# A change to a kernel

A Trainium2 kernel in raw Bass. Each change is traced through the code before it is run; then its result is given, and at the end why.

## The inputs

From the reference program:

~~~python
kernel_name = 'mk_gnn_preln_d4_gnn_r64_31b297'
~~~

The reference program's inputs, by name, type and shape:

~~~text
x: float32 [50000, 128]
src: int32 [12500]
dst: int32 [12500]
edge_type_100: int32 [12500]
L0_gnn_Ws: float32 [3, 128, 128]
L0_gnn_att_src: float32 [3, 128]
L0_gnn_att_dst: float32 [3, 128]
L0_gnn_bias: float32 [3, 128]
L1_gnn_basis_weights: float32 [4, 128, 128]
L1_gnn_coefficients: float32 [100, 4]
L1_gnn_loop_weight: float32 [128, 128]
L2_gnn_W_src: float32 [128, 128]
L2_gnn_attn_src: float32 [8, 16]
L2_gnn_attn_dst: float32 [8, 16]
L2_gnn_bias: float32 [128]
L3_gnn_W_neigh: float32 [128, 128]
L3_gnn_b_neigh: float32 [128]
L3_gnn_W_edge: float32 [128, 256]
L3_gnn_b_edge: float32 [128]
L3_gnn_W_lin: float32 [128, 256]
L3_gnn_b_lin: float32 [128]
~~~

## The kernel

This version passes the check below. Parts that the changes do not touch are left out, as marked.

~~~python
import concourse.bass as bass
from concourse import mybir
from contextlib import ExitStack, contextmanager
from itertools import count
F32 = mybir.dt.float32
I32 = mybir.dt.int32
U8 = mybir.dt.uint8
ALU = mybir.AluOpType
ACT = mybir.ActivationFunctionType
AX = mybir.AxisListType
N = 50000
C = 128
E = 12500
P = 128
BIG = 1.0e30
LN_EPS = 1e-5
# ... lines 17 to 21 left out
class Phase(ExitStack):
    def __init__(self, nc):
        super().__init__()
        self.nc, self.semaphores = nc, []
    def semaphore(self, name):
        self.semaphores.append(self.nc.alloc_semaphore(name))
        return self.semaphores[-1]
# ... lines 29 to 36 left out
class Affine:
    def __init__(self, register, a, b, first=1):
        self.register, self.a, self.b, self.first = register, a, b, first
# ... lines 40 to 63 left out
def stream(eng, *steps):
    deepest = max(lag for _, lag in steps)
    assert deepest <= GE
    with eng.register(f"stream_round_{next(REGISTERS)}") as own:
        def turn(n, round_=None):
            for step, lag in steps:
                if round_ is not None:
                    step(Affine(round_, GE, n - lag, 2), (n - lag) % GE)
                elif 0 <= n - lag < BLOCKS:
                    step(n - lag, (n - lag) % GE)
# ... lines 74 to 81 left out
T = 100
EP = T * P
J = 4
# ... lines 85 to 87 left out
NODES = 50048
# ... lines 89 to 97 left out
    sb = lambda n, s, d=F32: ctx.enter_context(nc.sbuf_tensor("k_" + n, s, d))
# ... lines 99 to 113 left out
    sb = lambda n, s, d=F32: ctx.enter_context(nc.sbuf_tensor("f_" + n, s, d))
# ... lines 115 to 119 left out
        "found": sb("found", [P, T, WORDS], I32),
# ... lines 121 to 135 left out
def keys(nc, w, k, f, t, ins):
    with phase(nc) as ctx:
        sb = lambda n, s, d=F32: ctx.enter_context(nc.sbuf_tensor("q_" + n, s, d))
        sem = lambda n: ctx.semaphore("q_" + n)
# ... lines 140 to 193 left out
        def _(eng):
# ... lines 195 to 202 left out
            rows = lambda x: x.rearrange("o (t p) -> (o t) p", p=P)
            eng.dma_start(rows(t["dst_row"]), RF[:, 0, :]).then_inc(s_pad, 16)
            eng.dma_start(rows(t["src_row"]), RF[:, 1, :]).then_inc(s_pad, 16)
            eng.dma_start(rows(t["type_row"]), RF[:, 2, :]).then_inc(s_pad, 16)
            eng.dma_start(t["dst_pad"][1:EP + 1, :].rearrange("(t p) o -> t (p o)", p=P), RF[:, 0, :]).then_inc(s_pad, 16)
            with nc.allow_non_contiguous_dma(reason="two words"):
                eng.dma_start(t["dst_pad"][0:EP + 2:EP + 1, :], ENDS[:, :]).then_inc(s_pad, 16)
            eng.wait_ge(s_pad, 80)
            eng.dma_start(PN[:, 0, :], t["dst_pad"][0:EP, :].rearrange("(t p) o -> t (p o)", p=P)).then_inc(s_pn, 16)
            eng.dma_start(PN[:, 1, :], t["dst_pad"][2:EP + 2, :].rearrange("(t p) o -> t (p o)", p=P)).then_inc(s_pn, 16)
# ... lines 213 to 227 left out
        def _(eng):
# ... lines 229 to 240 left out
            for c in range(T):
                eng.indirect_dma_start(out=t["maps"], out_offset=bass.IndirectOffsetOnAxis(ap=M1[:, c:c + 1], axis=0),
                                       in_=ID[:, c:c + 1], in_offset=None, bounds_check=NODES * WORDS - 1, oob_is_err=False).then_inc(s_map1, 16)
# ... lines 244 to 271 left out
        def _(eng):
            n = [0]
            def done(ins_):
                n[0] += 1
                ins_.then_inc(s_v, 1)
# ... lines 277 to 352 left out
            STEPS = 5
            def block_of(b, buf, loads):
# ... lines 355 to 357 left out
                rows = lambda x: x.rearrange("p (j q) -> p j q", j=J)
                v.tensor_tensor(EQ[:, :, :], rows(SB_[:, buf, :]), cols(k["src_col"])[:, :, None].to_broadcast([P, J, P]), ALU.is_equal).then_inc(s_loop, 1)
                v.tensor_scalar(OH[:, 0, :], TB[:, buf, :], RELF[:, 0:1], None, ALU.is_equal).then_inc(s_oh, 1)
                eng.wait_ge(s_loop, b * STEPS + 1)
                v.tensor_tensor(EQ[:, :, :], EQ[:, :, :], UPPER[:, None, :].to_broadcast([P, J, P]), ALU.mult).then_inc(s_loop, 1)
                eng.wait_ge(s_loop, b * STEPS + 2)
                v.tensor_reduce(DUP[:, :], EQ[:, :, :], AX.X, ALU.max).then_inc(s_loop, 1)
                eng.wait_ge(s_loop, b * STEPS + 3)
# ... lines 366 to 369 left out
                eng.wait_ge(s_loop, (b + 1) * STEPS)
# ... lines 371 to 379 left out
def rows_found(nc, k, f):
    with phase(nc) as ctx:
        sb = lambda n, s, d=F32: ctx.enter_context(nc.sbuf_tensor("n_" + n, s, d))
        OWNER, OWN, TMP, TMQ = (sb(n, [P, T]) for n in "owner own tmp tmq".split())
        s_v = ctx.semaphore("n_v")
        block = ctx.enter_context(nc.Block())
        @block.vector
        def _(eng):
            v = nc.vector
            n = [0]
            def done(ins_):
                n[0] += 1
                ins_.then_inc(s_v, 1)
                eng.wait_ge(s_v, n[0])
            done(v.tensor_copy(k["map_ix"][:, :], f["found"][:, :, 0]))
            done(v.tensor_copy(OWNER[:, :], f["found"][:, :, 1]))
            for j in range(1, J):
                done(v.tensor_copy(TMP[:, :], f["found"][:, :, 1 + j]))
# ... lines 398 to 405 left out
UNITS = 98
RING = 14
SHORT = 7
class Ticks:
    def __init__(self, ctx, name, first, units=UNITS):
        self.sem, self.first, self.last = ctx.semaphore(name), first, first + units
# ... lines 412 to 414 left out
class Tick:
    def __init__(self, number_, slot, turn, now=None, following=None):
        self.number, self.slot, self.turn, self.now, self.following = number_, slot, turn, now, following
# ... lines 418 to 442 left out
def local_chain(nc, x, out, w, f, t):
# ... lines 444 to 446 left out
    INVERT = 1
# ... lines 448 to 450 left out
    BACK, LAYER = 7, (None, 11, 15, 19)
    AHEAD = 5
    INVERTS = UNITS + STATS[3]
# ... lines 454 to 458 left out
    with phase(nc) as ctx:
        sb = lambda n, s, d=F32: ctx.enter_context(nc.sbuf_tensor("a_" + n, s, d))
        XA, XB = sb("xa", [P, RING, W]), sb("xb", [P, RING, W])
        NR = [sb(f"nr{k}", [P, 2, W]) for k in range(LNS)]
# ... lines 463 to 471 left out
        s_stats = ticks("stats", 0, INVERTS)
        s_diff, s_square, s_var, s_rstd, s_shift = (ticks(n, INVERT, INVERTS) for n in "diff square var rstd shift".split())
# ... lines 474 to 483 left out
        sem = lambda n: ctx.semaphore("a_" + n)
# ... lines 485 to 494 left out
        def _(eng):
            def load(slot, row):
# ... lines 497 to 505 left out
            def turn(s):
                u = s + AHEAD
                if u < UNITS:
                    if u >= RING:
                        eng.wait_ge(s_state[0].sem, u - RING + BACK + 1)
                    load(u % RING, row_of(u))
                u = s - LAYER[3]
                if u >= 0:
                    eng.wait_ge(s_state[3].sem, s + 1)
                    if u == UNITS - 1:
                        eng.wait_ge(stored[(u - 1) % RING], (UNITS - 2) // RING * 16 + 16)
                    store(u % RING, row_of(u))
# ... lines 518 to 531 left out
            for s in range(UNITS - RING, END):
                turn(s)
# ... lines 534 to 540 left out
        def _(eng):
# ... lines 542 to 548 left out
            def index(T):
                if isinstance(T.turn, int):
                    column = 0
                else:
                    column = (T.turn - 2) * PER
                    eng.wait_ge(s_put[GROUPS - 1], (T.turn - 1) * 32)
# ... lines 555 to 558 left out
            def stats(T, k, rows):
                for j in range(J):
                    last = v.bn_stats(ST[:, T.at(0, 2), k * J + j, :], rows[:, cols(j)])
                return last
            def round_(T, k):
                T.done(eng, s_squashed[k])
                h = HT[0][:, T.at(ROUND[k], SHORT), :]
                v.tensor_tensor(h, PS[ROUND_BANK[k]][:, :], h, ALU.add).then_inc(s_grown[k].sem, 1)
            def body(T):
                z = T.at(0, SHORT)
# ... lines 569 to 571 left out
                if T.holds(NORM[3]):
                    T.done_before(eng, s_shift)
                    T.done_before(eng, s_turned[3])
                    for j in range(1, J):
                        n = 3 * J + j
                        last = v.tensor_scalar(NR[3][:, T.at(NORM[3], 2), cols(j)], normed_rows(T, 3)[:, cols(j)],
                                               RS[:, T.at(1, SHORT), n:n + 1], NM[:, T.at(1, SHORT), n:n + 1], ALU.mult, ALU.add)
                    last.then_inc(s_normed_dve.sem, 1)
                if inverts:
                    before = ST[:, T.at(1, 2), :, :]
                    T.done_before(eng, s_stats)
                    v.tensor_tensor(DF[:, z, :], before[:, :, 1], before[:, :, 4], ALU.subtract)
                    v.tensor_tensor(SM[:, z, :], before[:, :, 1], before[:, :, 4], ALU.add)
                    v.scalar_tensor_tensor(QS[:, z, :], before[:, :, 2], LN_EPS * C, before[:, :, 5], ALU.add, ALU.add).then_inc(s_diff.sem, 1)
                last = None
                if T.holds(STATS[0]):
                    eng.wait_ge(loaded[T.at(0, RING)], T.turn * 16 + 16)
                    last = stats(T, 0, XA[:, T.at(0, RING), :])
# ... lines 590 to 600 left out
                if T.holds(BACK):
                    T.done(eng, s_back)
                    if isinstance(T.turn, int):
# ... lines 604 to 606 left out
                    else:
                        eng.wait_ge(stored[T.at(BACK, RING)], (T.turn - (T.slot < BACK)) * 16)
# ... lines 609 to 611 left out
                if T.holds(LAYER[1]):
                    T.done(eng, s_layer[1])
                    rows = XB[:, T.at(LAYER[1], RING), :]
                    v.scalar_tensor_tensor(rows, PS[LAYER_BANK[1]][:, :], 0.0, rows, ALU.max, ALU.add).then_inc(s_state[1].sem, 1)
                if T.holds(STATS[1]):
                    T.done(eng, s_state[0])
                    last = stats(T, 1, XB[:, T.at(STATS[1], RING), :])
                for k in (2, 3):
                    if T.holds(LAYER[k]):
                        T.done(eng, s_layer[k])
                        rows = XB[:, T.at(LAYER[k], RING), :]
                        v.tensor_tensor(rows, PS[LAYER_BANK[k]][:, :], rows, ALU.add).then_inc(s_state[k].sem, 1)
                    if T.holds(STATS[k]):
                        T.done(eng, s_state[k - 1])
                        last = stats(T, k, XB[:, T.at(STATS[k], RING), :])
                if last is not None:
                    last.then_inc(s_stats.sem, 1)
            run_ticks(eng, body, END)
        @block.gpsimd
        def _(eng):
            for s in (s_rstd, s_shift):
# ... lines 633 to 635 left out
            def own(c):
                if c // J:
                    eng.wait_ge(s_owner[c % J], 16 * (c // J))
                eng.indirect_dma_start(out=t["maps"], out_offset=bass.IndirectOffsetOnAxis(ap=f["own_at"][:, c:c + 1], axis=0),
                                       in_=f["number"][:, c:c + 1], in_offset=None, bounds_check=NODES * WORDS - 1,
                                       oob_is_err=False).then_inc(s_owner[c % J], 16)
            def end_rows(T, n):
                group = n // (2 * WIDE)
                c, side = n // 2, n % 2
                if n == 0:
                    eng.wait_ge(s_index, T.turn - 1)
                if n % (2 * WIDE) == 0:
                    eng.wait_ge(s_put[group], (T.turn - 1) * 32)
                    carry_waits(eng, w)
                eng.indirect_dma_start(out=GX[:, side, c, :], out_offset=None, in_=x,
                                       in_offset=bass.IndirectOffsetOnAxis(ap=GI[:, side, c:c + 1], axis=0),
                                       bounds_check=N - 1, oob_is_err=False).then_inc(s_got[group], 16)
            def body(T):
                z = T.at(0, SHORT)
                if T.holds(INVERT, INVERTS):
# ... lines 656 to 658 left out
                    nc.gpsimd.tensor_tensor(NM[:, z, :], NS[:, z, :], RS[:, z, :], ALU.mult).then_inc(s_shift.sem, 1)
# ... lines 660 to 669 left out
        def _(eng):
            for s in (*s_normed, *s_relu, *s_squashed):
                s.stand(eng)
            def norm(T, k):
                if not T.holds(NORM[k]):
                    return
                T.done_before(eng, s_shift)
                T.done_before(eng, s_turned[k])
                for j in range(J if k < 3 else 1):
                    n = k * J + j
                    last = nc.scalar.activation(NR[k][:, T.at(NORM[k], 2), cols(j)], normed_rows(T, k)[:, cols(j)], ACT.Identity,
                                                bias=NM[:, T.at(1, SHORT), n:n + 1], scale=RS[:, T.at(1, SHORT), n:n + 1])
                last.then_inc(s_normed[k].sem, 1)
            def relu(T, k):
# ... lines 684 to 686 left out
                nc.scalar.activation(HT[k][:, T.at(TURN[k], 2 if k else SHORT), :], PS[TURN_BANK[k]][:, :], ACT.Relu).then_inc(s_relu[k].sem, 1)
# ... lines 688 to 707 left out
        def _(eng):
# ... lines 709 to 724 left out
            def turn(T, k):
                if not T.holds(TURN[k]):
                    return
                T.done_before(eng, s_normed[k])
                if k == 3:
                    T.done_before(eng, s_normed_dve)
                free(T, *USES[k])
                for j in range(J):
                    last = nc.tensor.transpose(PS[TURN_BANK[k]][:, cols(j)], NR[k][:, T.at(TURN[k], 2), cols(j)], w["ident"][:, :])
                last.then_inc(s_turned[k].sem, 1)
            def round_(T, k):
# ... lines 736 to 739 left out
                nc.tensor.matmul(PS[ROUND_BANK[k]][:, :], w["aug0"][:, k, 0:C], HT[0][:, T.at(ROUND[k], SHORT), :],
                                 start=True, stop=True).then_inc(s_product[k].sem, 1)
            def back(T):
# ... lines 743 to 746 left out
                for j in range(J):
                    last = nc.tensor.transpose(PS[BACK_BANK][:, cols(j)], HT[0][:, T.at(BACK, SHORT), cols(j)], w["ident"][:, :])
# ... lines 749 to 760 left out
            def body(T):
                turn(T, 0)
                round_(T, 0)
                turn(T, 1)
# ... lines 765 to 767 left out
                turn(T, 2)
                layer(T, 1, w["loop"][:, :])
                turn(T, 3)
# ... lines 771 to 773 left out
def setup(nc, w, ins):
    with phase(nc) as ctx:
        sb = lambda n, s: ctx.enter_context(nc.sbuf_tensor(n, s, F32))
        sem = lambda n: ctx.semaphore(n)
# ... lines 778 to 819 left out
        def _(eng):
            nc.gpsimd.memset(w["ident"][:, :], 0.0).then_inc(s_pool, 1)
            nc.gpsimd.memset(w["ones"][:, :], 1.0).then_inc(s_pool, 1)
            nc.gpsimd.memset(w["ln_eps"][:, :], LN_EPS).then_inc(s_pool, 1)
# ... lines 824 to 854 left out
def alloc_weights(nc, ctx):
    sb = lambda n, s: ctx.enter_context(nc.sbuf_tensor("w_" + n, s, F32))
    w = {
        "carrier": ctx.enter_context(nc.semaphore("carrier")),
# ... lines 859 to 873 left out
class Norms:
    def __init__(self, nc, ctx, name, w):
        sb = lambda x, s: ctx.enter_context(nc.sbuf_tensor(name + x, s, F32))
        sem = lambda x: ctx.semaphore(name + x)
        self.nc, self.w = nc, w
        self.stats, self.moments = sb("_st", [P, GE, 2 * J, 6]), sb("_mv", [P, GE, 2 * J, 2])
        self.var_eps, self.rstd, self.shift = (sb(n, [P, GE, 2 * J]) for n in ("_ve", "_rs", "_sh"))
        self.s_stats, self.s_moments = sem("_stats"), sem("_moments")
        self.s_var_eps, self.s_rstd, self.s_shift = sem("_var_eps"), sem("_rstd"), sem("_shift")
        self.s_normed = [sem("_normed_src"), sem("_normed_dst")]
    def take(self, eng, rows, b, g):
        for n in range(2 * J):
            self.nc.vector.bn_stats(self.stats[:, g, n, :], rows[:, n // J, n % J, :]).then_inc(self.s_stats, 1)
        wait(eng, self.s_stats, (b + 1) * (2 * J))
        carry_waits(eng, self.w)
        for n in range(2 * J):
            self.nc.vector.bn_aggr(self.moments[:, g, n, :], self.stats[:, g, n, :]).then_inc(self.s_moments, 1)
    def invert(self, eng, b, g):
        wait(eng, self.s_moments, (b + 1) * (2 * J))
        self.nc.gpsimd.tensor_tensor(self.var_eps[:, g, :], self.moments[:, g, :, 1], self.w["ln_eps"][:, :], ALU.add).then_inc(self.s_var_eps, 1)
        wait(eng, self.s_var_eps, b + 1)
        self.nc.gpsimd.tensor_tensor(self.rstd[:, g, :], self.var_eps[:, g, :], self.w["neg_half"][:, :], ALU.pow).then_inc(self.s_rstd, 1)
    def shifts(self, eng, b, g):
        wait(eng, self.s_rstd, b + 1)
        carry_waits(eng, self.w)
        self.nc.vector.scalar_tensor_tensor(self.shift[:, g, :], self.moments[:, g, :, 0], -1.0, self.rstd[:, g, :],
                                            ALU.mult, ALU.mult).then_inc(self.s_shift, 1)
    def apply(self, eng, out, rows, side, b, g):
        wait(eng, self.s_rstd, b + 1)
        for j in range(J):
            n = side * J + j
            self.nc.vector.tensor_scalar(out[:, j, :], rows[:, j, :], self.moments[:, g, n, 0:1], self.rstd[:, g, n:n + 1],
                                         ALU.subtract, ALU.mult).then_inc(self.s_normed[side], 1)
    def apply_scalar(self, eng, out, rows, side, b, g):
        wait(eng, self.s_shift, b + 1)
        carry_waits(eng, self.w)
        for j in range(J):
            n = side * J + j
            self.nc.scalar.activation(out[:, j, :], rows[:, j, :], ACT.Identity, bias=self.shift[:, g, n:n + 1],
                                      scale=self.rstd[:, g, n:n + 1]).then_inc(self.s_normed[side], 1)
class Ends:
    def __init__(self, nc, ctx, name, w, k, t, src_table, dst_table, overlay):
        sem = lambda x: ctx.semaphore(name + x)
        self.nc, self.w, self.k, self.t, self.overlay = nc, w, k, t, overlay
        self.src_table, self.dst_table = src_table, dst_table
        self.A = ctx.enter_context(nc.sbuf_tensor(name + "_state", [P, GE, 2, J, C], F32))
        self.IX = ctx.enter_context(nc.sbuf_tensor(name + "_ix", [P, GE, J], I32))
        self.s_index = sem("_index")
        self.s_load = [sem(f"_load{g}") for g in range(GE)]
        self.s_over = [sem(f"_over{g}") for g in range(GE)]
    def load(self, eng, b, g):
        eng.dma_start(self.A[:, g, SRC, :, :], block_rows(self.t[self.src_table], b)).then_inc(self.s_load[g], 16)
        eng.dma_start(self.A[:, g, DST, :, :], block_rows(self.t[self.dst_table], b)).then_inc(self.s_load[g], 16)
    def index(self, eng, b, g):
        wait(eng, self.s_over[g], (b // GE) * (16 * J))
        carry_waits(eng, self.w)
        self.nc.vector.tensor_scalar(self.IX[:, g, :], tiles_of(self.k["map_ix"], b), 0.0, None, ALU.add).then_inc(self.s_index, 1)
    def gather(self, eng, b, g):
        wait(eng, self.s_index, b + 1)
        wait(eng, self.s_load[g], (b // GE + 1) * 32)
        carry_waits(eng, self.w)
        for j in range(J):
            eng.indirect_dma_start(out=self.A[:, g, SRC, j, :], out_offset=None, in_=self.t[self.dst_table],
                                   in_offset=bass.IndirectOffsetOnAxis(ap=self.IX[:, g, j:j + 1], axis=0),
                                   bounds_check=EP - 1, oob_is_err=False).then_inc(self.s_over[g], 16)
    def there(self, eng, b, g, sides=(SRC, DST)):
        if self.overlay and SRC in sides:
            wait(eng, self.s_over[g], (b // GE + 1) * (16 * J))
        wait(eng, self.s_load[g], (b // GE + 1) * 32)
class Moments:
    STEPS = 12
    def __init__(self, nc, ctx, name, w, ring, n):
        sb = lambda x, s, d=F32: ctx.enter_context(nc.sbuf_tensor(name + x, s, d))
        sem = lambda x: ctx.semaphore(name + x)
        self.nc, self.w, self.ring, self.n = nc, w, ring, n
        self.stats, self.moments = sb("_st", [P, ring, n, 6]), sb("_mv", [P, ring, n, 2])
        self.var_eps, self.half, self.square, self.rstd, self.shift = (sb(x, [P, ring, n]) for x in ("_ve", "_hf", "_sq", "_rs", "_sh"))
        self.s_stats, self.s_moments, self.s_newton, self.s_shift = sem("_stats"), sem("_moments"), sem("_newton"), sem("_shift")
    def newton(self, eng, b, step):
        v, g = self.nc.vector, b % self.ring
        ve, half, square, y = self.var_eps[:, g, :], self.half[:, g, :], self.square[:, g, :], self.rstd[:, g, :]
        if step == 0:
            eng.wait_ge(self.s_moments, b + 1)
            v.tensor_scalar(ve, self.moments[:, g, :, 1], LN_EPS, None, ALU.add).then_inc(self.s_newton, 1)
            return
        eng.wait_ge(self.s_newton, b * (self.STEPS - 1) + step)
        if step == 1:
            v.tensor_scalar(half, ve, -0.5, None, ALU.mult)
            v.tensor_scalar(y.bitcast(I32), ve.bitcast(I32), -0.5, 1597463007.0, ALU.mult, ALU.add).then_inc(self.s_newton, 1)
        elif step == self.STEPS - 1:
            v.scalar_tensor_tensor(self.shift[:, g, :], self.moments[:, g, :, 0], -1.0, y, ALU.mult, ALU.mult).then_inc(self.s_shift, 1)
        elif step % 3 == 2:
            v.tensor_tensor(square, y, y, ALU.mult).then_inc(self.s_newton, 1)
        elif step % 3 == 0:
            v.tensor_tensor(square, square, half, ALU.mult).then_inc(self.s_newton, 1)
        else:
            v.scalar_tensor_tensor(y, square, 1.5, y, ALU.add, ALU.mult).then_inc(self.s_newton, 1)
    def turn(self, eng, rows, b, last):
        v = self.nc.vector
        step = 0
        for n in range(self.n):
            if b <= last:
                ins_ = v.bn_stats(self.stats[:, b % self.ring, n, :], rows(n))
                if n == self.n - 1:
                    ins_.then_inc(self.s_stats, 1)
            if b and step < self.STEPS:
                self.newton(eng, b - 1, step)
                step += 1
        if b <= last:
            eng.wait_ge(self.s_stats, b + 1)
        for n in range(self.n):
            if b <= last:
                ins_ = v.bn_aggr(self.moments[:, b % self.ring, n, :], self.stats[:, b % self.ring, n, :])
                if n == self.n - 1:
                    ins_.then_inc(self.s_moments, 1)
            if n % 2 and b and step < self.STEPS:
                self.newton(eng, b - 1, step)
                step += 1
        assert not b or step == self.STEPS
def project(nc, w, k, t, r, heads, rhs, bias_row, kind, plus_x, keep):
    CW = C + 2 * heads
    first, normed = kind == "first", kind == "normed"
    sigmoid, norm, overlay = not normed, kind != "plain", not first
    RING, SHORT = 7, 3
    with phase(nc) as ctx:
        pre = f"p{r}_"
        sb = lambda n, s, d=F32: ctx.enter_context(nc.sbuf_tensor(pre + n, s, d))
        sem = lambda n: ctx.semaphore(pre + n)
        tables = ("xs", "xd") if first else (f"s{r}", f"d{r}")
        A = sb("a", [P, RING, 2, J, C])
        HT = sb("ht", [P, SHORT, 2, J * C])
        NR = HT[:, :, :, :].rearrange("p g s (j c) -> p g s j c", j=J)
        UP = sb("up", [P, SHORT, J, C]) if sigmoid else None
        XS = sb("xs", [P, SHORT, J, C]) if plus_x else None
        BR = sb("bias", [P, CW])
        mo = Moments(nc, ctx, pre + "mo", w, SHORT, 2 * J) if norm else None
        PT = [[ctx.enter_context(nc.psum_tensor(f"{pre}pt{n}{s}", [P, J, C], F32)) for s in range(2)] for n in range(2)]
# ... lines 1011 to 1017 stand in the diff
        cols = lambda j: slice(j * C, (j + 1) * C)
        held = lambda side, b: keep[side][:, b * J:(b + 1) * J, :]
        uses = lambda b: b // RING + 1
        @block.sync
        def _(eng):
            def load(b):
                g = b % RING
                if b >= RING:
                    eng.wait_ge(s_out[g], (uses(b) - 1) * OUTS)
                    eng.wait_ge(s_mm[DST], b - RING + 1)
                for side in (SRC, DST):
                    eng.dma_start(A[:, g, side, :, :], block_rows(t[tables[side]], b)).then_inc(s_load[g], 16)
            def load_x(b):
                if b >= SHORT:
                    eng.wait_ge(s_plus, b - SHORT + 1)
                eng.dma_start(XS[:, b % SHORT, :, :], block_rows(t["xs"], b)).then_inc(s_xs[b % SHORT], 16)
            def store(b):
                g = b % RING
                if first:
                    eng.wait_ge(s_normed[DST], b + 1)
                    eng.dma_start(block_rows(t["d0"], b), A[:, g, DST, :, :]).then_inc(s_out[g], 16)
                eng.wait_ge(s_next, b + 1)
                eng.dma_start(block_rows(t[f"s{r + 1}"], b), A[:, g, SRC, :, :]).then_inc(s_out[g], 16)
            for b in range(RING):
                load(b)
                if plus_x and b < SHORT:
                    load_x(b)
            for b in range(BLOCKS):
                store(b)
                if b and b - 1 + RING < BLOCKS:
                    load(b - 1 + RING)
                if plus_x and b + SHORT < BLOCKS:
                    load_x(b + SHORT)
            for g in range(RING):
                eng.wait_ge(s_out[g], OUTS * len(range(g, BLOCKS, RING)))
        if overlay:
            @block.gpsimd
            def _(eng):
                for b in range(BLOCKS):
# ... lines 1057 to 1069 stand in the diff
            v = nc.vector
            v.memset(BR[:, :], 0.0).then_inc(s_bias, 1)
            eng.wait_ge(s_bias, 1)
            v.tensor_copy(BR[:, 0:C], bias_row).then_inc(s_bias, 1)
            eng.wait_ge(s_bias, 2)
            wide = BR[:, None, :].to_broadcast([P, J, CW])
            def hold(b):
                for side in (SRC, DST):
                    eng.wait_ge(s_mm[side], b + 1)
                    v.tensor_tensor(held(("src", "dst")[side], b)[:, :, 0:CW], PM[side][:, :, 0:CW], wide, ALU.add).then_inc(s_keep[side], 1)
            def residual(b):
                g, grow = b % RING, UP[:, b % SHORT, :, :] if sigmoid else held("src", b)[:, :, 0:C]
                if sigmoid:
                    eng.wait_ge(s_sig, b + 1)
                else:
                    eng.wait_ge(s_keep[SRC], b + 1)
                if plus_x:
                    eng.wait_ge(s_xs[b % SHORT], (b // SHORT + 1) * 16)
                    v.tensor_tensor(grow, grow, XS[:, b % SHORT, :, :], ALU.add).then_inc(s_plus, 1)
                    eng.wait_ge(s_plus, b + 1)
                there(eng, b, SRC)
                v.tensor_tensor(A[:, g, SRC, :, :], A[:, g, SRC, :, :], grow, ALU.add).then_inc(s_next, 1)
            holds, residuals = (3, 4) if norm else (0, 1)
            for n in range(BLOCKS + residuals):
                if norm and n <= BLOCKS:
                    if n < BLOCKS:
                        there(eng, n)
                    mo.turn(eng, lambda m: A[:, n % RING, m // J, m % J, :], n, BLOCKS - 1)
# ... lines 1098 to 1102 left out
        def _(eng):
            def apply(b):
                g, m = b % RING, b % SHORT
                eng.wait_ge(mo.s_shift, b + 1)
                if normed and b >= SHORT:
                    eng.wait_ge(s_mm[DST], b - SHORT + 1)
                for side in (SRC, DST):
                    for j in range(J):
                        n = side * J + j
                        rows = A[:, g, side, j, :]
                        last = nc.scalar.activation(NR[:, m, side, j, :] if normed else rows, rows, ACT.Identity if normed else ACT.Relu,
                                                    bias=mo.shift[:, m, n:n + 1], scale=mo.rstd[:, m, n:n + 1])
                    last.then_inc(s_normed[side], 1)
            def copy(b):
                for side in (SRC, DST):
                    eng.wait_ge(s_tp, b * 2 + side + 1)
                    if b >= SHORT:
                        eng.wait_ge(s_mm[side], b - SHORT + 1)
                    nc.scalar.activation(HT[:, b % SHORT, side, :], PT[b % 2][side][:, :, :].rearrange("p j c -> p (j c)"),
                                         ACT.Relu if normed else ACT.Copy).then_inc(s_ht, 1)
            def squash(b):
                eng.wait_ge(s_keep[SRC], b + 1)
                if b >= SHORT:
                    eng.wait_ge(s_next, b - SHORT + 1)
                nc.scalar.activation(UP[:, b % SHORT, :, :], held("src", b)[:, :, 0:C], ACT.Sigmoid).then_inc(s_sig, 1)
# ... lines 1128 to 1136 left out
        def _(eng):
            def turn(b):
                for side in (SRC, DST):
                    if norm:
                        eng.wait_ge(s_normed[side], b + 1)
                    else:
                        there(eng, b, side)
                    if b >= 2:
                        eng.wait_ge(s_ht, (b - 2) * 2 + side + 1)
                    for j in range(J):
                        rows = NR[:, b % SHORT, side, j, :] if normed else A[:, b % RING, side, j, :]
                        last = nc.tensor.transpose(PT[b % 2][side][:, j, :], rows, w["ident"][:, :])
                    last.then_inc(s_tp, 1)
            def product(b):
                for side in (SRC, DST):
# ... lines 1152 to 1154 left out
                    for j in range(J):
                        last = nc.tensor.matmul(PM[side][:, j, 0:CW], HT[:, b % SHORT, side, cols(j)], rhs, start=True, stop=True)
                    last.then_inc(s_mm[side], 1)
            products = 1 if norm else 0
            for n in range(BLOCKS + products):
                if n < BLOCKS:
                    turn(n)
                if 0 <= n - products:
                    product(n - products)
def attend(nc, w, k, r, heads, keep, wm, ws, whole):
    H = heads
    with phase(nc) as ctx:
        pre = f"t{r}_"
        sb = lambda n, s, d=F32: ctx.enter_context(nc.sbuf_tensor(pre + n, s, d))
        sem = lambda n: ctx.semaphore(pre + n)
# ... lines 1170 to 1179 left out
        s_v, s_rows, s_edge, s_edge_t, s_carry, s_carry_t, s_exp_in, s_exp, s_alpha, s_cols = (
            sem(n) for n in "v rows edge edge_t carry carry_t exp_in exp alpha cols".split())
# ... lines 1182 to 1215 left out
        def _(eng):
# ... lines 1217 to 1219 left out
            def done(ins_):
                n[0] += 1
                ins_.then_inc(s_v, 1)
# ... lines 1223 to 1286 left out
def aggregate(nc, w, k, t, r, kind, heads, keep, wm, ws, plus_x, first, f=None):
    H = heads
    sigmoid = kind == "sigmoid"
    BANKS = -(-BLOCKS // J)
    with phase(nc) as ctx:
        pre = f"c{r}_"
        sb = lambda n, s, d=F32: ctx.enter_context(nc.sbuf_tensor(pre + n, s, d))
        sem = lambda n: ctx.semaphore(pre + n)
# ... lines 1295 to 1297 left out
        A = sb("a", [P, GE, J, C])
# ... lines 1299 to 1310 left out
        s_load = [sem(f"load{g}") for g in range(GE)]
        s_xd = [sem(f"xd{g}") for g in range(GE)]
        s_out = [sem(f"out{g}") for g in range(GE)]
        block = ctx.enter_context(nc.Block())
        heads_of = lambda x: x.rearrange("p j (h c) -> p j h c", h=H)
        over = lambda x: x[:, :, :, None].to_broadcast([P, J, H, C // H])
        rows = lambda side, b: tiles_of(keep[side], b)[:, :, 0:C]
# ... lines 1318 to 1321 left out
        def _(eng):
            def load(b, g):
# ... lines 1324 to 1326 left out
                    eng.dma_start(KB[:, g, :, :].rearrange("p j q -> p (j q)"),
                                  t["dst_row"][0:1, bass.ds(number(b) * (J * P), J * P)].to_broadcast([P, J * P])).then_inc(s_kb[g], 16)
                else:
                    wait(eng, s_wide, b - GE + 1)
                    carry_waits(eng, w)
                    eng.dma_start(SEL8[:, g, :, :].rearrange("p j q -> p (j q)"), sel_rows(b)).then_inc(s_sel_in[g], 16)
                wait(eng, s_out[g], (b // GE) * 16)
                carry_waits(eng, w)
                eng.dma_start(A[:, g, :, :], block_rows(t[f"d{r}"], b)).then_inc(s_load[g], 16)
                if plus_x:
                    eng.dma_start(XD[:, g, :, :], block_rows(t["xd"], b)).then_inc(s_xd[g], 16)
            def store_sel(b, g):
                wait(eng, s_sel, b + 1)
                carry_waits(eng, w)
                eng.dma_start(sel_rows(b), SEL8[:, g, :, :].rearrange("p j q -> p (j q)")).then_inc(s_sel_out[g], 16)
            def store(b, g):
                wait(eng, s_next, b + 1)
                carry_waits(eng, w)
                eng.dma_start(block_rows(t[f"d{r + 1}"], b), A[:, g, :, :]).then_inc(s_out[g], 16)
            stream(eng, (load, 0), *([(store_sel, 2)] if first else []), (store, 3))
            for g in range(GE):
                eng.wait_ge(s_out[g], 16 * ROUNDS_E)
# ... lines 1349 to 1362 stand in the diff
                def plus(b, g):
                    wait(eng, s_load[g], (b // GE + 1) * 16)
                    wait(eng, s_xd[g], (b // GE + 1) * 16)
                    nc.gpsimd.tensor_tensor(A[:, g, :, :], A[:, g, :, :], XD[:, g, :, :], ALU.add).then_inc(s_x, 1)
                stream(eng, (plus, 0))
        @block.vector
        def _(eng):
            v = nc.vector
            def select(b, g):
                wait(eng, s_kb[g], (b // GE + 1) * 16)
                wait(eng, s_sel_out[g], (b // GE) * 16)
                wait(eng, s_wide, b - GE + 1)
                carry_waits(eng, w)
                v.tensor_tensor(SEL8[:, g, :, :], KB[:, g, :, :], tiles_of(k["dst_col"], b)[:, :, None].to_broadcast([P, J, P]), ALU.is_equal).then_inc(s_sel, 1)
            def messages(b, g):
                v.tensor_tensor(heads_of(rows("src", b)), heads_of(rows("src", b)), over(tiles_of(wm, b)[:, :, 0:H]), ALU.mult).then_inc(s_ms, 1)
            stream(eng, (messages, 0))
            for b in range(ON_ACT, BLOCKS):
                v.tensor_tensor(heads_of(rows("dst", b)), heads_of(rows("dst", b)), over(tiles_of(ws, b)[:, :, 0:H]), ALU.mult).then_inc(s_own, 1)
            eng.wait_ge(s_new_pe, 1)
            eng.wait_ge(s_endt, 16 * (2 * J + 2))
            v.tensor_tensor(NEW[:, :, :], PN[0:T, :, :], ENDT[:, 2:4, :], ALU.add).then_inc(s_new, 1)
# ... lines 1385 to 1387 left out
            def update(b, g):
                wait(eng, s_pe, b + 1)
                carry_waits(eng, w)
                v.tensor_tensor(PS[g][:, :, :], PS[g][:, :, :], rows("dst", b), ALU.add).then_inc(s_u, 1)
            def add(b, g):
                wait(eng, s_sig if sigmoid else s_u, b + 1)
                wait(eng, s_load[g], (b // GE + 1) * 16)
# ... lines 1395 to 1454 left out
def relate(nc, w, k, t, r):
    M = C + 1
    with phase(nc) as ctx:
        pre = f"r{r}_"
        sb = lambda n, s: ctx.enter_context(nc.sbuf_tensor(pre + n, s, F32))
        sem = lambda n: ctx.semaphore(pre + n)
        ps = lambda n, s: ctx.enter_context(nc.psum_tensor(pre + n, s, F32))
        ends = Ends(nc, ctx, pre + "ends", w, k, t, f"s{r}", f"d{r}", True)
        A = ends.A
        HT = sb("ht", [P, GE, 2, J * C])
        NR = HT[:, :, :, :].rearrange("p g s (j c) -> p g s j c", j=J)
# ... lines 1466 to 1480 left out
        s_out = [sem(f"out{g}") for g in range(GE)]
        block = ctx.enter_context(nc.Block())
        @block.sync
        def _(eng):
            def load(b, g):
                wait(eng, s_out[g], (b // GE) * 32)
                carry_waits(eng, w)
                ends.load(eng, b, g)
# ... lines 1489 to 1492 left out
            def store(b, g):
                wait(eng, s_next, b + 1)
                carry_waits(eng, w)
                eng.dma_start(block_rows(t[f"s{r + 1}"], b), A[:, g, SRC, :, :]).then_inc(s_out[g], 16)
                wait(eng, s_next_dst, b + 1)
                carry_waits(eng, w)
                eng.dma_start(block_rows(t[f"d{r + 1}"], b), A[:, g, DST, :, :]).then_inc(s_out[g], 16)
            stream(eng, (load, 0), (store, 4))
            for g in range(GE):
                eng.wait_ge(s_out[g], 32 * ROUNDS_E)
# ... lines 1503 to 1512 left out
        def _(eng):
# ... lines 1514 to 1516 left out
            def stats(b, g):
# ... lines 1518 to 1555 left out
            stream(eng, (lambda b, g: ends.index(eng, b, g), 0), (degree, 4), (stats, 2), (mix, 3), (apply, 2), (select, 2), (finish, 4))
# ... lines 1557 to 1575 left out
        def _(eng):
            eng.wait_ge(s_zero, 2)
            def turn(b, g):
                for side in (SRC, DST):
                    wait(eng, nb.s_normed[side], (b + 1) * J)
                    wait(eng, s_ht, (b - 1) * 2 + side + 1)
                    for j in range(J):
                        last = nc.tensor.transpose(PT[side][:, j, :], NR[:, g, side, j, :], w["ident"][:, :])
                    last.then_inc(s_tp, 1)
# ... lines 1585 to 1608 left out
            stream(eng, (turn, 0), (product, 0), (tiles, 0))
def edge_messages(nc, w, k, t, r, out):
    M = C + 1
    MAP, HOLD, ACC, OUT = range(4)
    with phase(nc) as ctx:
        sb = lambda n, s, d=F32: ctx.enter_context(nc.sbuf_tensor("e_" + n, s, d))
        sem = lambda n: ctx.semaphore("e_" + n)
        IX = sb("ix", [P, GE, 4, J], I32)
        A = sb("a", [P, GE, 2, J, C])
        HT = sb("ht", [P, GE, 2, J * C])
        NR = HT[:, :, :, :].rearrange("p g s (j c) -> p g s j c", j=J)
# ... lines 1620 to 1633 left out
        s_load = [sem(f"load{g}") for g in range(GE)]
        s_over = [sem(f"over{g}") for g in range(GE)]
        s_hold = [sem(f"hold{g}") for g in range(GE)]
        s_out = [sem(f"out{g}") for g in range(GE)]
# ... lines 1638 to 1641 left out
        def _(eng):
            def load(b, g):
                wait(eng, s_sz_out[g], (b // GE) * 16)
                carry_waits(eng, w)
                eng.dma_start(A[:, g, SRC, :, :], block_rows(t[f"s{r}"], b)).then_inc(s_load[g], 16)
# ... lines 1647 to 1657 left out
            stream(eng, (load, 0), (store, 3))
# ... lines 1659 to 1662 left out
        def _(eng):
            def gather(b, g, what, side, j, s):
                eng.indirect_dma_start(out=A[:, g, side, j, :], out_offset=None, in_=t[f"d{r}"],
                                       in_offset=bass.IndirectOffsetOnAxis(ap=IX[:, g, what, j:j + 1], axis=0),
                                       bounds_check=EP - 1, oob_is_err=False).then_inc(s, 16)
            def transfers(j):
                def states(b, g):
                    if j == 0:
                        wait(eng, s_ix, b + 1)
                        wait(eng, s_load[g], (b // GE + 1) * 16)
                        wait(eng, s_out[g], (b // GE) * (16 * J))
                    carry_waits(eng, w)
                    gather(b, g, MAP, SRC, j, s_over[g])
                    gather(b, g, HOLD, DST, j, s_hold[g])
                def results(b, g):
# ... lines 1678 to 1684 left out
                    eng.indirect_dma_start(out=out, out_offset=bass.IndirectOffsetOnAxis(ap=IX[:, g, OUT, j:j + 1], axis=0),
                                           in_=A[:, g, DST, j, :], in_offset=None,
                                           bounds_check=N - 1, oob_is_err=False).then_inc(s_out[g], 16)
# ... lines 1688 to 1690 left out
            for g in range(GE):
                eng.wait_ge(s_out[g], 16 * J * ROUNDS_E)
        @block.vector
        def _(eng):
            v = nc.vector
            v.memset(MS[:, :, :, C:M], 1.0).then_inc(s_one, 1)
            def index(b, g):
                for s in (s_out[g], s_over[g], s_hold[g]):
# ... lines 1699 to 1705 left out
            def stats(b, g):
                wait(eng, s_over[g], (b // GE + 1) * (16 * J))
# ... lines 1708 to 1732 left out
            stream(eng, (stats, 2), (apply, 2), (index, 0), (select, 2), (combine, 2), (messages, 2))
# ... lines 1734 to 1761 left out
        def _(eng):
            eng.wait_ge(s_one, 1)
            def turn(b, g):
                for side in (SRC, DST):
                    wait(eng, nb.s_normed[side], (b + 1) * J)
                    wait(eng, s_ht, (b - 1) * 2 + side + 1)
                    for j in range(J):
                        last = nc.tensor.transpose(PT[side][:, j, :], NR[:, g, side, j, :], w["ident"][:, :])
                    last.then_inc(s_tp, 1)
# ... lines 1771 to 1795 left out
            stream(eng, (turn, 0), (product, 0), (edges, 0))
def edge_outputs(nc, w, k, t, out):
    M = C + 1
    with phase(nc) as ctx:
        sb = lambda n, s, d=F32: ctx.enter_context(nc.sbuf_tensor("o_" + n, s, d))
        sem = lambda n: ctx.semaphore("o_" + n)
        IX = sb("ix", [P, GE, J], I32)
# ... lines 1803 to 1810 left out
        s_load = [sem(f"load{g}") for g in range(GE)]
        s_out = [sem(f"out{g}") for g in range(GE)]
        block = ctx.enter_context(nc.Block())
        before = lambda b, g: b - (1 if g == 0 else 2)
        @block.sync
        def _(eng):
            def load(b, g):
                wait(eng, s_out[g], (b // GE) * (16 * J))
                carry_waits(eng, w)
                eng.dma_start(ACC[:, g, :, :], block_rows(t["acc"], b)).then_inc(s_load[g], 16)
                eng.dma_start(GT[:, g, :], t["gt"][bass.ds(number(b) * P, P), :]).then_inc(s_load[g], 16)
                eng.dma_start(SZ[:, g, :, :], block_rows(t["sz"], b)).then_inc(s_load[g], 16)
            stream(eng, (load, 0))
        @block.gpsimd
        def _(eng):
            def write(b, g):
# ... lines 1827 to 1829 left out
                for j in range(J):
                    eng.indirect_dma_start(out=out, out_offset=bass.IndirectOffsetOnAxis(ap=IX[:, g, j:j + 1], axis=0),
                                           in_=SZ[:, g, j, :], in_offset=None,
                                           bounds_check=N - 1, oob_is_err=False).then_inc(s_out[g], 16)
            stream(eng, (write, 0))
            for g in range(GE):
                eng.wait_ge(s_out[g], 16 * J * ROUNDS_E)
        @block.vector
        def _(eng):
            v = nc.vector
            def count_(b, g):
                wait(eng, s_out[g], (b // GE) * (16 * J))
                carry_waits(eng, w)
                v.tensor_scalar(IX[:, g, :], tiles_of(k["out_s_ix"], b), 0.0, None, ALU.add).then_inc(s_ix, 1)
                wait(eng, s_load[g], (b // GE + 1) * 48)
# ... lines 1845 to 1858 left out
        def _(eng):
            def turn(b, g):
                wait(eng, s_load[g], (b // GE + 1) * 48)
                wait(eng, s_s, before(b, g) + 1)
                for j in range(J):
                    last = nc.tensor.transpose(PT[g % 2][:, j, :], ACC[:, g, j, 0:C], w["ident"][:, :])
                last.then_inc(s_tp, 1)
# ... lines 1866 to 1931 left out
~~~

## The check

Each version is built for the chip and then run in the instruction-level simulator with its race detector on. The run must end, and the outputs must be finite and agree with the reference within bounds. A version can fail by a data race, a semaphore race, a deadlock, NaN or inf, wrong values, a read of memory that it has not written, or a refusal by the build. The simulator fills memory that was never written with NaN and refuses most reads of bytes that still belong to an earlier tile. The race detector takes semaphore waits and drains, with what follows from them, as order. Queue order serves between TensorE's matmuls and transposes, except in the row-tile case below; on another engine it does not order a compute instruction's write after an earlier compute instruction's read, whatever the distance. It also counts as data races, when nothing orders them, two engines on one PSUM bank and 32-partition quadrant, reads included; two matmuls from different row tiles of one tiling mode into one bank and quadrant; and two Pool instructions in which different Q7 cores both read or both write the same 16 partitions, the cores being counted from each operand's start partition. A wait on an engine's compute instruction covers its earlier compute instructions. Most reads of SBUF or PSUM bytes last written under another tensor's name are refused, padding included.

## Change 1, to the kernel above

~~~diff
--- before.py
+++ after.py
@@ -1011,7 +1011,8 @@
         PM = [ctx.enter_context(nc.psum_tensor(f"{pre}pm{n}", [P, J, 256], F32)) for n in range(2)]
         s_bias, s_tp, s_ht, s_sig, s_next, s_plus = (sem(n) for n in "bias tp ht sig next plus".split())
         s_normed, s_mm, s_keep = ([sem(f"{n}{side}") for side in ("src", "dst")] for n in ("normed_", "mm_", "keep_"))
-        s_load, s_over, s_out = ([sem(f"{n}{g}") for g in range(RING)] for n in ("load", "over", "out"))
+        s_load, s_out = ([sem(f"{n}{g}") for g in range(RING)] for n in ("load", "out"))
+        s_over = [sem(f"over{j}") for j in range(J)]
         s_xs = [sem(f"xs{g}") for g in range(SHORT)]
         OUTS = 32 if first else 16
         block = ctx.enter_context(nc.Block())
@@ -1057,13 +1058,16 @@
                     g = b % RING
                     eng.wait_ge(s_load[g], uses(b) * 32)
                     for j in range(J):
+                        if b:
+                            eng.wait_ge(s_over[j], 16 * b)
                         eng.indirect_dma_start(out=A[:, g, SRC, j, :], out_offset=None, in_=t[f"d{r}"],
                                                in_offset=bass.IndirectOffsetOnAxis(ap=k["map_ix"][:, b * J + j:b * J + j + 1], axis=0),
-                                               bounds_check=EP - 1, oob_is_err=False).then_inc(s_over[g], 16)
+                                               bounds_check=EP - 1, oob_is_err=False).then_inc(s_over[j], 16)
         def there(eng, b, side=None):
             g = b % RING
             if overlay and side != DST:
-                eng.wait_ge(s_over[g], uses(b) * (16 * J))
+                for j in range(J):
+                    eng.wait_ge(s_over[j], 16 * (b + 1))
             eng.wait_ge(s_load[g], uses(b) * 32)
         @block.vector
         def _(eng):
@@ -1349,14 +1353,18 @@
                 if first:
                     eng.wait_ge(s_sel_out[g], 16 * ROUNDS_E)
         if first:
-            s_found = sem("found")
+            s_found = [sem(f"found{j}") for j in range(J)]
             @block.gpsimd
             def _(eng):
                 for n in range(T):
+                    lane, turn = n % J, n // J
+                    if turn:
+                        eng.wait_ge(s_found[lane], 16 * turn)
                     eng.indirect_dma_start(out=f["found"][:, n, :], out_offset=None, in_=t["maps"].rearrange("(n a) o -> n (a o)", a=WORDS),
                                            in_offset=bass.IndirectOffsetOnAxis(ap=f["map_at"][:, n:n + 1], axis=0),
-                                           bounds_check=NODES - 1, oob_is_err=False).then_inc(s_found, 16)
-                eng.wait_ge(s_found, 16 * T)
+                                           bounds_check=NODES - 1, oob_is_err=False).then_inc(s_found[lane], 16)
+                for lane in range(J):
+                    eng.wait_ge(s_found[lane], 16 * (T // J))
         if plus_x:
             @block.gpsimd
             def _(eng):
~~~

### Trace

1. The hunks in order.
   - Hunk 1, in `project`: `s_over` leaves the RING-long list (seven semaphores, `over0` to `over6`) and becomes `[sem(f"over{j}") for j in range(J)]`, four semaphores. `s_load` and `s_out` stay RING long.
   - Hunk 2, Pool part: before each gather of column j, for b > 0, `eng.wait_ge(s_over[j], 16 * b)` is added, and the gather increments `s_over[j]`. Its destination is still `A[:, g, SRC, j, :]`.
   - Hunk 2, `there`: the single wait on `s_over[g]` becomes four waits `s_over[j] >= 16 * (b + 1)`.
   - Hunk 3, in `aggregate`: `s_found` becomes four lanes, with a wait per lane before each gather after the first, and four final waits at `16 * (T // J)`.

2. Semaphore arithmetic in `project`. T = 100 and J = 4. The `map_ix` slice `b * J + j` over [P, T] gives 25 blocks, so b runs from 0 to 24.
   - b = 0: no waits on `s_over`; four gathers go out and each lane rises to 16.
   - b = 1: lane j waits for 16, issues, and the lane rises to 32.
   - b = 12: lane j waits for 192 and rises to 208.
   - b = 24: it waits for 384 and rises to 400.
   - `there(b)` waits for 16 * (b + 1): 16 at b = 0, 208 at b = 12, 400 at b = 24. Each number equals the lane's value after gather b.

3. Can partial completions of a later gather fill the count of an earlier one? The Trainium skill's DMA page warns that two DMAs in flight on one semaphore can satisfy a wait before the first has fully landed. On lane j, gather b is issued only after `eng.wait_ge(s_over[j], 16 * b)`, which needs the full sixteen of gather b - 1. At most one DMA is in flight per lane, so a wait for 16 * (b + 1) can be met only by gather b's own increments. The per-lane wait is what closes this.

4. Late waits. `residual(b)` runs on Vector with n = b + 4 when `norm` is set, and calls `there(eng, b, SRC)`. The lanes may already stand above 16 * (b + 1). The counts only rise within the block, and Vector has already met `there(eng, n)` for larger n. The wait is redundant, and not ambiguous.

5. Is the data in A ordered as before?
   - The load of block b writes both sides of slot g = b % 7. The gather waits `s_load[g] >= uses(b) * 32`. For b = 7, uses = 2, so the count is 64, which needs both loads of both uses. The load-to-gather overwrite is ordered.
   - The load of b = 7 into slot 0 waits `s_out[0] >= (uses - 1) * OUTS`. With overlay, `first` is false, so that is 16. The store of block 0 waited `s_next >= 1`. That increment comes from the Vector add, which stood behind `there(eng, 0, SRC)` and so behind all four lanes at 16. Gather 0 has landed before slot 0 is reloaded.
   - Does removing the slot from the semaphore lose the tie between gather and slot? Lane value 16 * (b + 1) names block b exactly, and block b names slot b % 7. Nothing is lost.

6. Readers. Vector calls `there(eng, n)` with side None, so `side != DST` holds and all four lanes are waited before `bn_stats` reads SRC. In the plain kind, TensorE calls `there(eng, b, side)`. For SRC it waits all four lanes before transposing columns 0 to 3; for DST it waits only on `s_load`, and the gathers do not touch DST. In the norm kinds, ScalarE waits `mo.s_shift`, which follows Vector's statistics and their `there`.

7. Index range and leftovers. Would any use of `s_over[g]` with g up to 6 remain and overrun a four-long list? The printed uses in `project` are the gather and `there`, and both now use j. Lines 1098 to 1102, 1128 to 1136 and 1152 to 1154 are left out; nothing printed points to a use there. `Ends` and `edge_messages` keep their own `s_over`. When `first` is true, overlay is false, so the lanes are allocated and never used, and `there` skips them.

8. Deadlock in `project`. Pool at block b now also needs gather b - 1 of the same lane complete. That gather was issued earlier by Pool itself and its DMA depends on nothing further. Pool also waits on `s_load[g]`, which depends on stores of block b - 7, whose gathers were issued long before. The waits form no cycle.

9. End of `project`. Pool does not wait for the gathers of b = 24. Vector's `there` for b = 24 waits 400 on each lane, and Vector's last residual follows it. Sync then waits `s_out` for every slot. Every increment is thus observed before the block ends. The body of `phase`, which may clear the semaphores, is left out; every lane comes from `sem`, which registers it in `ctx.semaphores`.

10. `aggregate`, the found gathers. n = 0 to 3: lane = n, turn = 0, no wait. n = 4: lane 0, turn 1, waits 16. n = 50: lane 2, turn 12, waits 192. n = 99: lane 3, turn 24, waits 384, after which the lane reaches 400. Each lane has T // J = 25 gathers with no remainder, so the final wait is 16 * 25 = 400 on each. That covers all 100 gathers, and the counts are reachable.

11. Does anything else use `s_found` as a single semaphore? The printed uses are the allocation, the increment and the waits, all inside `if first`. The reader of `f["found"]` is `rows_found`, a separate phase. Some of `aggregate` (1395 to 1454) is left out. The local name `turn` is an integer inside this Pool function, and no function of that name is called in it.

12. If `plus_x` is also set, Pool's `plus` follows these gathers. Before the change it stood behind `wait_ge(s_found, 16 * T)`; now it stands behind four waits for the same gathers. The gathers read `t["maps"]` and `f["map_at"]`, neither of which is written by a printed line of this phase, so no new cycle forms.

13. Resources and names. `project` has three semaphores fewer; `aggregate` with `first` has three more. The skill gives 256 semaphores on the core, of which some are reserved. `project` already holds a few dozen, and the printed lists of `aggregate` are of similar size, so three more are not near the limit as far as the printed lines show. `found0` to `found3` clash with no printed name. The indirect operands are unchanged, so legality does not move.

14. Weighing. The riskiest new access is Vector's and TensorE's read of `A[:, g, SRC, j, :]` after counts shared across ring slots. It is closed by `eng.wait_ge(s_over[j], 16 * b)` before each gather, together with the four waits in `there`. The found counts divide evenly, and no cycle was found. The remaining doubt lies in left-out lines that might still name the old semaphores. The forecast is a pass, with more serial gathers and unchanged values.

Verdict before the run: it passes the check (chance of passing: 94 in 100).

### Result

The version passed the check. It also gave the right result on a Trainium2 chip.

## Why change 1 passed

A near version failed with a semaphore race:

~~~text
SemaphoreRace: Pool (I-12335) waits for semaphore $147 c0_found >= 16, which can be met by Pool (I-12323) (incremented it to 16) and also by Pool (I-12332) (incremented it to 64): on hardware the wait may pass after either.
~~~

From that version to this one (the hunks that bear on the fault; one other is left out):

~~~diff
--- before.py
+++ after.py
@@ -1062,5 +1012,6 @@
         s_bias, s_tp, s_ht, s_sig, s_next, s_plus = (sem(n) for n in "bias tp ht sig next plus".split())
         s_normed, s_mm, s_keep = ([sem(f"{n}{side}") for side in ("src", "dst")] for n in ("normed_", "mm_", "keep_"))
-        s_load, s_over, s_out = ([sem(f"{n}{g}") for g in range(RING)] for n in ("load", "over", "out"))
+        s_load, s_out = ([sem(f"{n}{g}") for g in range(RING)] for n in ("load", "out"))
+        s_over = [sem(f"over{j}") for j in range(J)]
         s_xs = [sem(f"xs{g}") for g in range(SHORT)]
         OUTS = 32 if first else 16
@@ -1101,8 +1052,4 @@
             for g in range(RING):
                 eng.wait_ge(s_out[g], OUTS * len(range(g, BLOCKS, RING)))
-        def landed(eng, m):
-            if m >= 0:
-                b, j = divmod(m, J)
-                eng.wait_ge(s_over[b % RING], (uses(b) - 1) * (16 * J) + 16 * (j + 1))
         if overlay:
             @block.gpsimd
@@ -1112,12 +1059,14 @@
                     eng.wait_ge(s_load[g], uses(b) * 32)
                     for j in range(J):
-                        landed(eng, b * J + j - FLIGHT)
+                        if b:
+                            eng.wait_ge(s_over[j], 16 * b)
                         eng.indirect_dma_start(out=A[:, g, SRC, j, :], out_offset=None, in_=t[f"d{r}"],
                                                in_offset=bass.IndirectOffsetOnAxis(ap=k["map_ix"][:, b * J + j:b * J + j + 1], axis=0),
-                                               bounds_check=EP - 1, oob_is_err=False).then_inc(s_over[g], 16)
+                                               bounds_check=EP - 1, oob_is_err=False).then_inc(s_over[j], 16)
         def there(eng, b, side=None):
             g = b % RING
             if overlay and side != DST:
-                eng.wait_ge(s_over[g], uses(b) * (16 * J))
+                for j in range(J):
+                    eng.wait_ge(s_over[j], 16 * (b + 1))
             eng.wait_ge(s_load[g], uses(b) * 32)
         @block.vector
@@ -1405,14 +1354,16 @@
                     eng.wait_ge(s_sel_out[g], 16 * ROUNDS_E)
         if first:
-            s_found = sem("found")
+            s_found = [sem(f"found{j}") for j in range(J)]
             @block.gpsimd
             def _(eng):
                 for n in range(T):
-                    if n >= J:
-                        eng.wait_ge(s_found, 16 * (n - J + 1))
+                    lane, turn = n % J, n // J
+                    if turn:
+                        eng.wait_ge(s_found[lane], 16 * turn)
                     eng.indirect_dma_start(out=f["found"][:, n, :], out_offset=None, in_=t["maps"].rearrange("(n a) o -> n (a o)", a=WORDS),
                                            in_offset=bass.IndirectOffsetOnAxis(ap=f["map_at"][:, n:n + 1], axis=0),
-                                           bounds_check=NODES - 1, oob_is_err=False).then_inc(s_found, 16)
-                eng.wait_ge(s_found, 16 * T)
+                                           bounds_check=NODES - 1, oob_is_err=False).then_inc(s_found[lane], 16)
+                for lane in range(J):
+                    eng.wait_ge(s_found[lane], 16 * (T // J))
         if plus_x:
             @block.gpsimd
~~~

The place most easily broken is a wait on a partial total while several gathers feed one semaphore. The near version did this in `aggregate`. All gathers incremented one `s_found`, and from n = 4 Pool waited for `16 * (n - J + 1)`, which is 16 at n = 4. Gathers 0 to 3 were already in flight on that semaphore, so any of their completions can supply the 16. The message says so: I-12335 waits for 16, which both I-12323 (to 16) and I-12332 (to 64) can meet. These are likely gathers 0 and 3.

The passing version gives each lane its own semaphore, and `eng.wait_ge(s_found[lane], 16 * turn)` asks for everything issued on that lane so far. Only one gather per lane is then in flight, and the last values are 16 * 25 = 400.

In `project` the near version's `landed` waited on partial values of `s_over[b % RING]`, with up to `FLIGHT` gathers in flight, a value that is not printed. For any value above 1 that is the same form, but the run stopped earlier or elsewhere, so this fault is not shown by a run. Here `eng.wait_ge(s_over[j], 16 * b)` closes it.

The rule comes from the message and from the skill's DMA page, which says that two DMAs in flight on one semaphore can fill each other's count. The kernel before the change avoided it by waiting only for the full total, `16 * T`.

The trace in hindsight. The forecast was right. Step 3 decided it for `project`: one gather in flight per lane makes each wait exact. Step 10 recounted the found lanes correctly, 25 gathers and 400 each, but did not restate that argument for them. One claim in step 4 is false at the end: "Vector has already met `there(eng, n)` for larger n". For b = 24 the largest n passed to `there` is 24 itself; the wait is still exact, because 400 is the lane's final value. The pass settles the doubts of steps 7, 9 and 11 about left-out lines as far as the check goes. Step 13 rested on an estimate of the semaphores in `aggregate`, and the build accepted them.

To carry over. When a change throttles DMAs by waiting on a running count, check that each increment of that semaphore which a wait does not count is ordered after the wait, or after the increments that the wait counts. A wait for the oldest of several in flight needs a semaphore per lane.
